# A change to a kernel

A Trainium2 kernel in raw Bass. Each change is traced through the code before it is run; then its result is given, and at the end why.

## The inputs

The reference program's inputs, by name, type and shape:

~~~text
L0_attn_x: float32 [1, 2048, 128]
L0_attn_W_dq: float32 [128, 32]
L0_attn_W_uq: float32 [32, 128]
L0_attn_W_dkv: float32 [128, 32]
L0_attn_W_uk: float32 [32, 128]
L0_attn_W_uv: float32 [32, 128]
L0_attn_W_o: float32 [128, 128]
L0_ffn_weight: float32 [128, 128]
L0_ffn_bias: float32 [128]
L0_ffn_delta_w: float32 [128, 4]
L0_ffn_delta_act: float32 [1]
L1_attn_w_qkv: float32 [128, 192]
L1_attn_w_o: float32 [128, 128]
L1_ffn_expert_sel: float32 [16, 128]
L1_ffn_keys: float32 [16, 128, 32]
L1_ffn_values: float32 [16, 32, 128]
L1_ffn_route_scale: float32 [1]
~~~

## The kernel

This version passes the check below. Parts that the changes do not touch are left out, as marked.

~~~python
from contextlib import ExitStack
import numpy as np
import concourse.bass as bass
from concourse import mybir
F32 = mybir.dt.float32
BF16 = mybir.dt.bfloat16
I32 = mybir.dt.int32
U32 = mybir.dt.uint32
ALU = mybir.AluOpType
ACT = mybir.ActivationFunctionType
AX = mybir.AxisListType
P = 128
D = 128
T = 2048
NT = T // P
CH = 4
NC = NT // CH
C = CH * P
H = 16
DK = D // H
QUAD = 4
NQ = H // QUAD
QKW = (H + NQ) * DK
E = 16
EH = 32
TOPK = 4
BLK = 32
NB = D // BLK
LORA = 32
SPLIT = 6 * DK
PAIR = 2 * SPLIT
MROWS = 3
SCALE = 1.0 / float(np.sqrt(DK))
MASKED = -1e30
LN_EPS = 1e-5
L2_EPS = 1e-10
TINY = 1e-30
ROUND = 1.5 * 2.0 ** 22
UNITS = sum(2 * j + 2 for j in range(NC))
EXPS = QUAD * UNITS
STEPS = [(slot, j) for slot in range(2) for j in range(NC)]
STAGED = 16 * 2 * QUAD
LEAD = 5
PREP0 = ["stats", "root_a", "quant", "quant_t", "quant_tc", "ffn", "add_ffn", "root", "norm", "norm_t", "norm_tc", "down", "down_c", "up",
         "split", "spill"]
ATT_OUT = ["att_t", "att_tc", "att_o", "add_att"]
FFN = ["root", "quant", "quant_t", "quant_tc", "ffn", "add_ffn"]
MOE = ["root", "norm", "norm_t", "norm_tc", "logits", "sigmoid", "gates", "experts", "add"]
PREP1 = ["root", "norm", "norm_t", "norm_tc", "qkv", "qkv_c", "square", "root_qk", "rope", "qk_t", "split", "spill"]
def staged(*parts):
    return [(tag, stage) for tag, stages in parts for stage in stages]
BETWEEN = staged(("out0", ATT_OUT), ("mid", FFN), ("moe0", MOE), ("prep1", PREP1))
AFTER = staged(("out1", ATT_OUT), ("moe1", MOE))
def skewed(stages):
    for slot in range(len(stages) + NC - 1):
        for c in range(NC):
            if 0 <= slot - c < len(stages):
                yield stages[slot - c], c
def unit_blocks(j, u):
    if u < 2 * j:
        return [(2 * u, 0, 0), (2 * u + 1, 0, C)]
    if u == 2 * j:
        return [(CH * j, 0, 0), (CH * j + 1, P, C)]
    return [(CH * j + 2, 2 * P, 0), (CH * j + 3, 3 * P, 2 * P)]
def unit_width(j, u):
    _, first, at = unit_blocks(j, u)[1]
    return at + C - first
def subunits(k):
    return [(u, h) for u in range(2 * STEPS[k][1] + 2) for h in range(QUAD)]
def at_step(k):
    return sum(len(subunits(a)) for a in range(k))
def ring_plan(i):
    last = at_step(len(STEPS))
    plan = [[] for _ in range(last + 2)]
    if i == 0:
        seq = []
        for k, (_, j) in enumerate(STEPS):
            for n in range(QUAD * CH * (j + 1)):
                if k >= 1 and n == 2:
                    seq.append(("rows", k - 1))
                seq.append(("max", k, n))
        seq.append(("rows", len(STEPS) - 1))
        at, done = 0, seq.index(("rows", 0)) + 1 + 5
        plan[0] = seq[:done]
        for k in range(1, len(STEPS)):
            until, target = at_step(k) - LEAD, seq.index(("rows", k)) + 1
            part = seq[done:target]
            for n in range(until - at):
                plan[at + n + 1] += part[len(part) * n // (until - at):len(part) * (n + 1) // (until - at)]
            at, done = until, target
    for k in range(len(STEPS)):
        plan[at_step(k + 1) + QUAD + 2 if k + 1 < len(STEPS) else last + 1].append(("out", k))
    return plan
PLAN = [ring_plan(i) for i in range(2)]
RING = [[entry for part in plan for entry in part] for plan in PLAN]
def ring_entries(i, n):
    first = sum(len(part) for part in PLAN[i][:n + 1])
    return range(first, first + len(PLAN[i][n + 1]))
def build(nc, x_in, w_dq, w_uq, w_dkv, w_uk, w_uv, w_o0, w_q4, b_q4, delta_w, delta_a, w_qkv, w_o1,
          sel_t, keys, values, route, rope, out):
    ctx = ExitStack()
    with ctx:
        def sb(name, shape, dt=F32):
            return ctx.enter_context(nc.sbuf_tensor(name, shape, dt))
        def sem(name):
            return ctx.enter_context(nc.semaphore(name))
        def sems(tag, names):
            return {n: sem(f"{tag}_{n}") for n in names}
        X = sb("X", [P, NT, D])
        Y = sb("Y", [P, NT, D])
        YT = sb("YT", [P, T])
# ... lines 112 to 125 left out
        ga = sb("ga", [P, 1])
        wqkv = sb("wqkv", [P, QKW + NQ * DK])
        selt = sb("selt", [P, E])
        keys_s = sb("keys_s", [P, E * EH])
# ... lines 130 to 133 left out
        ident = sb("ident", [P, P])
        identb = sb("identb", [P, P], BF16)
        tri = sb("tri", [P, 2, P])
        trib = sb("trib", [P, 2, P], BF16)
        amax = sb("amax", [P, NT])
        scale = sb("scale", [P, NT])
# ... lines 140 to 145 left out
        VN = sb("VN", [P, NT, D])
        qkv_s = sb("qkv_s", [P, NC, CH, QKW])
        ss = sb("ss", [P, NC, CH * (H + NQ)])
        QS = sb("QS", [P, 2, QUAD, T], BF16)
        KS = sb("KS", [P, 2, 2, T], BF16)
        VS = sb("VS", [P, 2, QUAD, NT, 32])
        PT = sb("PT", [P, 2, QUAD, 2 * C])
        OS = sb("OS", [P, 2, C])
        ON = sb("ON", [P, NT, D])
        rden = sb("rden", [P, 2, CH, QUAD])
        mxp = sb("mxp", [P, QUAD, CH, NC])
        negm = sb("negm", [P, QUAD, CH])
        mrest = sb("mrest", [P, QUAD, CH])
# ... lines 159 to 171 left out
        ST = [ctx.enter_context(nc.psum_tensor(f"ST{i}", [P, 2 * C], F32)) for i in range(2)]
        ST2 = ctx.enter_context(nc.psum_tensor("ST2", [P, 2 * C], F32))
        PS = [ctx.enter_context(nc.psum_tensor(f"PS{i}", [P, C], F32)) for i in range(2)]
        bank = [b[:, C * a:C * (a + 1)] for b in ST + [ST2] for a in range(2)] + [b[:, :] for b in PS]
        PO = PS[0]
        st_bufs = [ST, ST + [ST2]]
        ring_banks = [[bank[4], bank[5], bank[7]], [bank[7]]]
        scratch = nc.dram_tensor("split_scratch", [2, 6, P, T], BF16).ap()
        Q_SPILL = [(0, 3, 0, 0), (3, 2, 1, 0), (5, 1, 2, 0)]
        K_SPILL = [(0, 3, 0, 1), (3, 2, 0, 1), (5, 1, 0, 1)]
        s_x = [sem(f"x_loaded{c}") for c in range(NC)]
        s_w4 = sem("ffn_weight_loaded")
        s_w = sem("weights_loaded")
# ... lines 185 to 198 left out
        sem_of = {"out0": sems("out0", ATT_OUT), "out1": sems("out1", ATT_OUT), "mid": sems("mid", FFN + ["stats"]),
                  "moe0": sems("moe0", moe_names), "moe1": sems("moe1", moe_names), "prep1": p1}
        att = [sems(f"att{i}", ["staged0", "staged1", "v_staged", "st_ready", "exp_done", "pv_done", "po_ready", "po_copied",
                                "ring_ready", "ring_done", "mx_red", "mparts",
                                "m_staged0", "m_staged1", "rden"]) for i in range(2)]
        s_out = sem("output_stored")
        block = ctx.enter_context(nc.Block())
        def tiles(c):
            return slice(CH * c, CH * (c + 1))
        def chunk(c):
            return slice(C * c, C * (c + 1))
        def sums_copy(eng, copy, i, it, k):
            eng.wait_ge(att[i]["pv_done"], it * (2 * UNITS) + at_step(k + 1) // QUAD)
            if k >= 2:
                eng.wait_ge(att[i]["ring_ready"], it * len(RING[i]) + RING[i].index(("out", k - 2)) + 1)
            copy(OS[:, k % 2, :], PO[:, :]).then_inc(att[i]["po_copied"], 1)
        @block.sync
        def _(sp):
            xv = x_in.rearrange("b (t p) d -> p (b t) d", p=P)
            for dst, src in ((w4[:, :], w_q4), (dw[:, :], delta_w),
                             (da[:, :], delta_a.unsqueeze(0).broadcast_to([P, 1]))):
                sp.dma_start(dst, src).then_inc(s_w4, 16)
            for c in range(NC):
                sp.dma_start(X[:, tiles(c), :], xv[:, tiles(c), :]).then_inc(s_x[c], 16)
            for dst, src in (
                (bias[:, :], b_q4.unsqueeze(0)), (wdown[:, 0:LORA], w_dq), (wdown[:, LORA:2 * LORA], w_dkv),
                (wup[0:LORA, 0, :], w_uq), (wup[LORA:2 * LORA, 0, :], w_uk), (wup[LORA:2 * LORA, 1, :], w_uv),
# ... lines 226 to 229 left out
            ):
                sp.dma_start(dst, src).then_inc(s_w, 16)
            def spill(s, krows, c):
                sp.wait_ge(s["split"], c + 1)
                for a, n, rows in ((0, P, Q_SPILL), (1, krows, K_SPILL)):
                    for row, k, part, step in rows:
                        src = split[0:n, a, part:part + k, chunk(c)] if step else \
                            split[0:n, a, part, chunk(c)].unsqueeze(1).broadcast_to([n, k, C])
                        sp.dma_start(scratch[a, row:row + k, 0:n, chunk(c)].rearrange("s p t -> p s t"),
                                     src).then_inc(s["spill"], 16)
            def stage(i, g):
                slot = g % 2
                if g >= 2:
                    sp.wait_ge(att[i]["pv_done"], UNITS * (g - 1))
                for h in range(QUAD):
                    r0, pair = SPLIT * (h % 2), h // 2
                    q0 = (QUAD * g + h) * DK
                    k0 = q0 if i == 0 else g * DK
                    sp.dma_start(QS[r0:r0 + SPLIT, slot, h, :],
                                 scratch[0, :, q0:q0 + DK, :]).then_inc(att[i][f"staged{slot}"], 16)
                    sp.dma_start(KS[r0:r0 + SPLIT, slot, pair, :],
                                 scratch[1, :, k0:k0 + DK, :]).then_inc(att[i][f"staged{slot}"], 16)
            def stage_max(g, j):
                n = NC * g + j
                sp.wait_ge(att[0]["ring_done"], len(RING[0]) * (g // 2) + RING[0].index(("rows", n % len(STEPS))) + 1)
                for h in range(QUAD):
                    m = MROWS * CH
                    sp.dma_start(QS[PAIR:PAIR + MROWS, g % 2, h, chunk(j)],
                                 mrows[m * h:m * (h + 1), n % 2, :]).then_inc(att[0][f"m_staged{n % 2}"], 16)
            for c in range(NC):
                spill(a0, P, c)
            sp.wait_ge(a0["spill"], 16 * 6 * NC)
            sp.wait_ge(s_slots, 1)
            stage(0, 0)
            stage(0, 1)
            for g in range(NQ):
                for j in range(NC):
                    if g >= 1 and g + 1 < NQ and j == 1:
                        stage(0, g + 1)
                    stage_max(g, j)
            for c in range(NC):
                spill(p1, NQ * DK, c)
            sp.wait_ge(p1["spill"], 16 * 6 * NC)
            for g in range(NQ):
                stage(1, g)
            ov = out.rearrange("b (t p) d -> p (b t) d", p=P)
            for c in range(NC):
                sp.wait_ge(sem_of["moe1"]["add"], c + 1)
                sp.dma_start(ov[:, tiles(c), :], X[:, tiles(c), :]).then_inc(s_out, 16)
            sp.wait_ge(s_out, 16 * NC)
        @block.gpsimd
        def _(pool):
            nc.gpsimd.memset(ident[:, :], 0.0)
            nc.gpsimd.memset(tri[:, :, :], 0.0)
            nc.gpsimd.memset(ones[:, :], 1.0)
            nc.gpsimd.memset(mpad[:, :], 0.0)
            nc.gpsimd.iota(iota[:, :], pattern=[[1, E]], base=0, channel_multiplier=0,
                           allow_small_or_imprecise_dtypes=True).then_inc(s_setup, 1)
            pool.wait_ge(s_setup, 1)
            nc.gpsimd.affine_select(out=ident[:, :], in_=ident[:, :], compare_op=ALU.not_equal, fill=1.0,
                                    base=0, pattern=[[-1, P]], channel_multiplier=1).then_inc(s_masks, 1)
            nc.gpsimd.affine_select(out=tri[:, 0, :], in_=tri[:, 0, :], compare_op=ALU.is_ge, fill=MASKED,
                                    base=0, pattern=[[1, P]], channel_multiplier=-1).then_inc(s_masks, 1)
            nc.gpsimd.affine_select(out=tri[:, 1, :], in_=tri[:, 1, :], compare_op=ALU.is_ge, fill=MASKED,
                                    base=0, pattern=[[-1, P]], channel_multiplier=1).then_inc(s_masks, 1)
            nc.gpsimd.memset(VS[:, :, :, :, :], 1.0)
            nc.gpsimd.memset(QS[:, :, :, :], 0.0)
            nc.gpsimd.memset(KS[:, :, :, :], 1.0).then_inc(s_slots, 1)
            pool.wait_ge(s_slots, 1)
            def stage_v(i, g, slot):
                for h in range(QUAD):
                    v0 = g * (QUAD * DK) + h * DK if i == 0 else g * DK
                    nc.gpsimd.tensor_copy(VS[:, slot, h, :, 0:DK],
                                          VN[:, :, bass.ds(v0, DK)]).then_inc(att[i]["v_staged"], 1)
            for i, s in ((0, a0), (1, p1)):
                pool.wait_ge(s["v_c"] if i == 0 else s["qkv_c"], NC)
                for g in range(NQ):
                    if g >= 2:
                        pool.wait_ge(att[i]["pv_done"], UNITS * (g - 1))
                    stage_v(i, g, g % 2)
        @block.tensor
        def _(pe):
            mm = nc.tensor.matmul
            def transposes(src, b, s, before, name, c):
                pe.wait_ge(before, c + 1)
                if c >= 1:
                    pe.wait_ge(s[name + "c"], c)
                for t in range(CH):
                    last = nc.tensor.transpose(bank[b][:, P * t:P * (t + 1)], src(CH * c + t), ident[:, :])
                last.then_inc(s[name], 1)
            def quant_matmul(b, s, c):
                pe.wait_ge(s["quant_tc"], c + 1)
                if c == 0:
                    pe.wait_ge(s_w4t, 1)
                else:
                    pe.wait_ge(s["add_ffn"], c)
                for t in range(CH):
                    o = bank[b][:, P * t:P * (t + 1)]
                    n = CH * c + t
                    mm(o, YT[:, P * n:P * (n + 1)], w4t[:, :], start=True, stop=False)
                    last = mm(o, ones[:, :], bias[:, :], start=False, stop=True)
                last.then_inc(s["ffn"], 1)
            def att_out(i, stg, c):
# ... lines 333 to 335 left out
                if stg == "att_o":
# ... lines 337 to 339 left out
                    for t in range(CH):
                        n = CH * c + t
                        last = mm(bank[1][:, P * t:P * (t + 1)], YT[:, P * n:P * (n + 1)], wo[:, i, :],
                                  start=True, stop=True)
                    last.then_inc(s["att_o"], 1)
            def experts(s, stg, c):
                if stg == "norm_t":
                    transposes(lambda n: Y[:, n, :], 0, s, s["norm"], "norm_t", c)
                if stg == "logits":
                    pe.wait_ge(s["norm_tc"], c + 1)
                    if c >= 1:
                        pe.wait_ge(s["sigmoid"], c)
                    for t in range(CH):
                        n = CH * c + t
                        last = mm(bank[7][:, E * t:E * (t + 1)], YT[:, P * n:P * (n + 1)], selt[:, :],
                                  start=True, stop=True)
                    last.then_inc(s["logits"], 1)
                if stg == "experts":
                    def hidden(n):
                        if n >= 2:
                            pe.wait_ge(s["gated"], n - 1)
                        mm(bank[2 + n % 2], YT[:, P * n:P * (n + 1)], keys_s[:, :], start=True,
                           stop=True).then_inc(s["hidden"], 1)
                    def hidden_t(n):
                        pe.wait_ge(s["gated"], n + 1)
                        if n >= 2:
                            pe.wait_ge(s["hidden_tc"], n - 1)
                        for a in range(E * EH // P):
                            last = nc.tensor.transpose(bank[4 + n % 2][:, P * a:P * (a + 1)],
                                                       hid[:, n % 2, P * a:P * (a + 1)], ident[:, :])
                        last.then_inc(s["hidden_t"], 1)
                    def outs(n):
                        pe.wait_ge(s["hidden_tc"], n + 1)
                        for a in range(E * EH // P):
                            last = mm(bank[6][:, P * (n % CH):P * (n % CH + 1)], hidt[:, n % 2, P * a:P * (a + 1)],
                                      vals_s[:, a, :], start=(a == 0), stop=(a == E * EH // P - 1))
                        return last
                    if c >= 1:
                        pe.wait_ge(s["add"], c)
                    for t in range(CH + 2):
                        if t < CH:
                            hidden(CH * c + t)
                        if 1 <= t < CH + 1:
                            hidden_t(CH * c + t - 1)
                        if t >= 2:
                            last = outs(CH * c + t - 2)
                    last.then_inc(s["experts"], 1)
            def attention(i):
                s = att[i]
                rows = P if i == 0 else PAIR
                per = 2 * EXPS
                st = st_bufs[i]
                tile_cols = lambda t: slice(P * t, P * (t + 1))
                ring = len(RING[i])
                banks = ring_banks[i]
                def scores(it, k, u, h):
                    slot, j = STEPS[k]
                    n = at_step(k) + QUAD * u + h
                    if n >= len(st):
                        pe.wait_ge(s["exp_done"], it * per + (n - len(st) + 1))
                    if u == 0 and h == 0 and i == 0:
                        pe.wait_ge(s[f"m_staged{j % 2}"], it * (16 * QUAD * NC) + 16 * QUAD * (k // 2 + 1))
                    for kt, q0, at in unit_blocks(j, u):
                        diagonal = kt >= CH * j
                        w = C - q0
                        last = mm(st[n % len(st)][:, at:at + w], KS[0:rows, slot, h // 2, tile_cols(kt)],
                                  QS[0:rows, slot, h, C * j + q0:C * (j + 1)], start=True, stop=not diagonal)
                        if diagonal:
                            last = mm(st[n % len(st)][:, at:at + P], identb[:, :], trib[:, 0, :], start=False, stop=True)
                    last.then_inc(s["st_ready"], 1)
                def pv(it, k, u, a):
                    slot, j = STEPS[k]
                    v = at_step(k) // QUAD + u
                    if a == 0:
                        pe.wait_ge(s["exp_done"], it * per + QUAD * (v + 1))
                        if u == 0 and j == 0:
                            pe.wait_ge(s["v_staged"], it * (2 * QUAD) + QUAD * (slot + 1))
                        if u == 0 and k >= 1:
                            pe.wait_ge(s["po_copied"], it * len(STEPS) + k)
                    kt, q0, at = unit_blocks(j, u)[a]
                    w = C - q0
                    for h in range(QUAD):
                        last = mm(PO[32 * h:32 * (h + 1), q0:C], VS[:, slot, h, kt, :],
                                  PT[:, v % 2, h, at:at + w], start=(kt == 0), stop=(kt == CH * j + 3))
                    if a == 1:
                        last.then_inc(s["pv_done"], 1)
                def ring_entry(it, e):
                    kind, k = RING[i][e][0:2]
                    slot, j = STEPS[k]
                    to = banks[e % len(banks)]
                    if e >= len(banks):
                        pe.wait_ge(s["ring_done"], it * ring + (e - len(banks) + 1))
                    if kind == "out":
                        pe.wait_ge(s["po_copied"], it * len(STEPS) + k + 1)
                        for t in range(CH):
                            last = nc.tensor.transpose(to[:, tile_cols(t)], OS[:, k % 2, tile_cols(t)], ident[:, :])
                        last.then_inc(s["ring_ready"], 1)
                        return
                    if kind == "rows":
                        pe.wait_ge(s["mparts"], it * len(STEPS) + k + 1)
                        nc.tensor.transpose(to[:, 0:P // 2].bitcast(BF16), mpad[:, :],
                                            identb[:, :]).then_inc(s["ring_ready"], 1)
                        return
                    n = RING[i][e][2]
                    h, t, kc = n // (CH * (j + 1)), n // (j + 1) % CH, n % (j + 1)
                    if n == 0 and j == 0:
                        pe.wait_ge(s[f"staged{slot}"], it * STAGED + STAGED)
                    diagonal = kc == j
                    w = P * (t + 1) if diagonal else C
                    last = mm(to[:, 0:w], QS[0:PAIR, slot, h, tile_cols(CH * j + t)],
                              KS[0:PAIR, slot, h // 2, C * kc:C * kc + w], start=True, stop=not diagonal)
                    if diagonal:
                        last = mm(to[:, w - P:w], identb[:, :], trib[:, 1, :], start=False, stop=True)
                    last.then_inc(s["ring_ready"], 1)
                def body(it):
                    for e in ring_entries(i, -1):
                        ring_entry(it, e)
                    behind = None
                    for k, (slot, j) in enumerate(STEPS):
                        if i == 1 and j == 0:
                            pe.wait_ge(s[f"staged{slot}"], it * STAGED + STAGED)
                        for u, h in subunits(k):
                            scores(it, k, u, h)
                            if h % 2 == 1 and behind:
                                pv(it, *behind, h // 2)
                            for e in ring_entries(i, at_step(k) + QUAD * u + h):
                                ring_entry(it, e)
                            if h == QUAD - 1:
                                behind = (k, u)
                    for a in range(2):
                        pv(it, *behind, a)
                    for e in ring_entries(i, at_step(len(STEPS))):
                        ring_entry(it, e)
                    pe.wait_ge(s["ring_done"], it * ring + ring)
                with pe.Fori(0, NQ // 2) as it:
                    body(it)
            pe.wait_ge(s_w4q, 1)
            pe.wait_ge(s_masks, 3)
            nc.tensor.transpose(bank[7][:, 0:P], w4[:, :], ident[:, :]).then_inc(s_w4p, 1)
            pe.wait_ge(s_w, 16 * 14)
            pe.wait_ge(s_const, 2)
            for stg, c in skewed(PREP0):
                if stg == "quant_t":
                    transposes(lambda n: Y[:, n, :], 0, a0, a0["quant"], "quant_t", c)
                if stg == "ffn":
                    quant_matmul(1, a0, c)
                if stg == "norm_t":
                    transposes(lambda n: Y[:, n, :], 2, a0, a0["norm"], "norm_t", c)
                if stg == "down":
                    pe.wait_ge(a0["norm_tc"], c + 1)
                    if c >= 1:
                        pe.wait_ge(a0["down_c"], c)
                    mm(bank[3][0:2 * LORA, :], wdown[:, :], YT[:, chunk(c)], start=True,
                       stop=True).then_inc(a0["down"], 1)
                if stg == "up":
                    pe.wait_ge(a0["down_c"], c + 1)
                    if c >= 1:
                        pe.wait_ge(a0["split"], c)
                        pe.wait_ge(a0["v_c"], c)
                    mm(bank[4], wup[0:LORA, 0, :], ct[0:LORA, chunk(c)], start=True, stop=True)
                    mm(bank[5], wup[LORA:2 * LORA, 0, :], ct[LORA:2 * LORA, chunk(c)], start=True, stop=True)
                    for t in range(CH):
                        n = CH * c + t
                        last = mm(bank[6][:, P * t:P * (t + 1)], ct[LORA:2 * LORA, P * n:P * (n + 1)],
                                  wup[LORA:2 * LORA, 1, :], start=True, stop=True)
                    last.then_inc(a0["up"], 1)
            attention(0)
            for (part, stg), c in skewed(BETWEEN):
                if part == "out0":
                    att_out(0, stg, c)
                if part == "mid":
                    s = sem_of["mid"]
                    if stg == "quant_t":
                        if c == 0:
                            pe.wait_ge(sem_of["out0"]["att_tc"], NC)
                        transposes(lambda n: Y[:, n, :], 0, s, s["quant"], "quant_t", c)
                    if stg == "ffn":
                        if c == 0:
                            pe.wait_ge(sem_of["out0"]["add_att"], NC)
                        quant_matmul(1, s, c)
                if part == "moe0":
                    if stg == "norm_t" and c == 0:
                        pe.wait_ge(sem_of["mid"]["quant_tc"], NC)
                    experts(sem_of["moe0"], stg, c)
                if part == "prep1":
                    if stg == "norm_t":
                        if c == 0:
                            pe.wait_ge(sem_of["moe0"]["norm_tc"], NC)
                        transposes(lambda n: Y[:, n, :], 0, p1, p1["norm"], "norm_t", c)
                    if stg == "qkv":
                        pe.wait_ge(p1["norm_tc"], c + 1)
                        if c >= 1:
                            pe.wait_ge(p1["qkv_c"], c)
                        else:
                            pe.wait_ge(sem_of["moe0"]["gated"], NT)
                        w = QKW + NQ * DK
# ... lines 536 to 552 left out
            for (part, stg), c in skewed(AFTER):
                if part == "out1":
                    att_out(1, stg, c)
                else:
                    if stg == "norm_t" and c == 0:
                        pe.wait_ge(sem_of["out1"]["att_tc"], NC)
                    experts(sem_of["moe1"], stg, c)
        @block.scalar
        def _(act):
            def copy(dst, src):
                return nc.scalar.activation(dst, src, ACT.Copy)
            def root(s, c, before="stats", name="root"):
                act.wait_ge(s[before], c + 1)
                nc.scalar.activation(sd[:, tiles(c)], sd[:, tiles(c)], ACT.Sqrt).then_inc(s[name], 1)
            def copy_t(b, s, before, name, c):
                act.wait_ge(s[before], c + 1)
                copy(YT[:, chunk(c)], bank[b]).then_inc(s[name], 1)
            def first_parts(s, before, krows, c):
                act.wait_ge(s[before], c + 1)
                copy(split[:, 0, 0, chunk(c)], bank[4])
                copy(split[0:krows, 1, 0, chunk(c)], bank[5][0:krows, :]).then_inc(s["q1"], 1)
# ... lines 574 to 587 left out
            def attention(i):
                s = att[i]
                per = 2 * EXPS
                st = st_bufs[i]
                def body(it):
                    for k, (slot, j) in enumerate(STEPS):
                        for u, h in subunits(k):
                            n = at_step(k) + QUAD * u + h
                            v = n // QUAD
                            act.wait_ge(s["st_ready"], it * per + (n + 1))
                            if h == 0 and v >= 2:
                                act.wait_ge(s["pv_done"], it * (2 * UNITS) + (v - 1))
                            w = unit_width(j, u)
                            nc.scalar.activation(PT[:, v % 2, h, 0:w], st[n % len(st)][:, 0:w],
                                                 ACT.Exp, scale=SCALE).then_inc(s["exp_done"], 1)
                            if i == 0 and k >= 1 and (u, h) == (0, QUAD - 1):
                                sums_copy(act, copy, i, it, k - 1)
                    if i == 0:
                        sums_copy(act, copy, i, it, len(STEPS) - 1)
                    else:
                        act.wait_ge(s["pv_done"], it * (2 * UNITS) + 2 * UNITS)
                with act.Fori(0, NQ // 2) as it:
                    body(it)
# ... lines 611 to 669 left out
        def _(dve):
            chain = [0]
            def link(ins):
                chain[0] += 1
                ins.then_inc(s_dve, 1)
                dve.wait_ge(s_dve, chain[0])
            def stats(s, c, name="stats"):
                for n in range(CH * c, CH * (c + 1)):
                    last = nc.vector.bn_stats(stat[:, n, :], X[:, n, :])
                link(last)
                for n in range(CH * c, CH * (c + 1)):
                    last = nc.vector.bn_aggr(mv[:, n, :], stat[:, n, :])
                link(last)
                nc.vector.tensor_scalar(sd[:, tiles(c)], mv[:, tiles(c), 1], LN_EPS, None, ALU.add).then_inc(s[name], 1)
            def norm(s, c, before="root"):
                dve.wait_ge(s[before], c + 1)
                link(nc.vector.reciprocal(rstd[:, tiles(c)], sd[:, tiles(c)]))
                for n in range(CH * c, CH * (c + 1)):
                    last = nc.vector.tensor_scalar(Y[:, n, :], X[:, n, :], mv[:, n, 0:1], rstd[:, n:n + 1],
                                                   ALU.subtract, ALU.mult)
                return last
# ... lines 691 to 708 left out
            def quant_norm(s, c, before="root"):
                link(norm(s, c, before))
                quantise(Y[:, tiles(c), :].rearrange("p t d -> p (t d)"), CH * NB,
                         ga[:, 0:1].broadcast_to([P, CH * NB])).then_inc(s["quant"], 1)
                dve.wait_ge(s["quant"], c + 1)
            def add(s, before, b, factor, c):
                dve.wait_ge(s[before], c + 1)
                x = X[:, tiles(c), :].rearrange("p t d -> p (t d)")
                return nc.vector.scalar_tensor_tensor(out=x, in0=bank[b], scalar=factor, in1=x,
                                                      op0=ALU.mult, op1=ALU.add)
            def other_parts(s, krows, c):
                dve.wait_ge(s["q1"], c + 1)
                for a, n in ((0, P), (1, krows)):
                    part = lambda k: split[0:n, a, k, chunk(c)]
                    r = rest[0:n, a, :]
                    link(nc.vector.tensor_tensor(r, bank[4 + a][0:n, :], part(0), ALU.subtract))
                    link(nc.vector.tensor_copy(part(1), r))
                    last = nc.vector.tensor_tensor(part(2), r, part(1), ALU.subtract)
                    if a == 0:
                        link(last)
                last.then_inc(s["split"], 1)
            def experts(s, stg, c):
                if stg == "norm":
                    norm(s, c).then_inc(s["norm"], 1)
                if stg == "gates":
                    dve.wait_ge(s["sigmoid"], c + 1)
                    for n in range(CH * c, CH * (c + 1)):
                        last = nc.vector.max(top[:, n, :], prob[:, n, :])
                    link(last)
                    for n in range(CH * c, CH * (c + 1)):
# ... lines 739 to 747 left out
                    link(nc.vector.tensor_reduce(gs, g, AX.X, ALU.add))
                    link(nc.vector.tensor_scalar(gs, gs, 1e-9, None, ALU.max))
                    link(nc.vector.reciprocal(gs, gs))
                    link(nc.vector.tensor_scalar(gs, gs, route_s[:, 0:1], None, ALU.mult))
# ... lines 752 to 754 left out
                if stg == "experts":
                    for t in range(CH):
                        n = CH * c + t
                        dve.wait_ge(s["hidden"], n + 1)
                        if n >= 2:
                            dve.wait_ge(s["hidden_t"], n - 1)
                        h = bank[2 + n % 2].rearrange("p (e h) -> p e h", e=E)
                        nc.vector.scalar_tensor_tensor(
                            out=hid[:, n % 2, :].rearrange("p (e h) -> p e h", e=E), in0=h, scalar=0.0,
                            in1=gate[:, n, :].unsqueeze(2).broadcast_to([P, E, EH]), op0=ALU.max,
                            op1=ALU.mult).then_inc(s["gated"], 1)
                if stg == "add":
                    add(s, "experts", 6, 0.5, c).then_inc(s["add"], 1)
                    dve.wait_ge(s["add"], c + 1)
            def attention(i):
                s = att[i]
                ring = len(RING[i])
                banks = ring_banks[i]
                def ring_entry(it, e):
                    kind, k = RING[i][e][0:2]
                    slot, j = STEPS[k]
                    src = banks[e % len(banks)]
                    if kind == "out":
                        if i == 1:
                            sums_copy(dve, nc.vector.tensor_copy, i, it, k)
                        dve.wait_ge(s["ring_ready"], it * ring + (e + 1))
                        out_norm(it, k, src)
                    elif kind == "rows":
                        if k >= 2:
                            dve.wait_ge(s[f"m_staged{k % 2}"], it * (16 * QUAD * NC) + 16 * QUAD * (k // 2))
                        dve.wait_ge(s["ring_ready"], it * ring + (e + 1))
                        nc.vector.tensor_copy(mrows[:, k % 2, :], src[:, 0:P // 2].bitcast(BF16)[
                            0:QUAD * MROWS * CH, :]).then_inc(s["ring_done"], 1)
                    else:
                        n = RING[i][e][2]
                        h, t, kc = n // (CH * (j + 1)), n // (j + 1) % CH, n % (j + 1)
                        w = P * (t + 1) if kc == j else C
                        dve.wait_ge(s["ring_ready"], it * ring + (e + 1))
                        nc.vector.tensor_reduce(mxp[:, h, t, kc:kc + 1], src[:, 0:w], AX.X,
                                                ALU.max).then_inc(s["ring_done"], 1)
                        if n == QUAD * CH * (j + 1) - 1:
                            dve.wait_ge(s["ring_done"], it * ring + (e + 1))
                            row_max(it, k, j)
                def row_max(it, k, j):
                    r = 4 * len(STEPS)
                    nc.vector.tensor_reduce(negm[:, :, :], mxp[:, :, :, 0:j + 1], AX.X, ALU.max,
                                            negate=True).then_inc(s["mx_red"], 1)
                    dve.wait_ge(s["mx_red"], it * r + (4 * k + 1))
                    nc.vector.tensor_copy(mparts[:, :, 0, :], negm[:, :, :]).then_inc(s["mx_red"], 1)
                    dve.wait_ge(s["mx_red"], it * r + (4 * k + 2))
                    nc.vector.tensor_tensor(mrest[:, :, :], negm[:, :, :], mparts[:, :, 0, :],
                                            ALU.subtract).then_inc(s["mx_red"], 1)
                    dve.wait_ge(s["mx_red"], it * r + (4 * k + 3))
                    nc.vector.tensor_copy(mparts[:, :, 1, :], mrest[:, :, :]).then_inc(s["mx_red"], 1)
                    dve.wait_ge(s["mx_red"], it * r + (4 * k + 4))
                    nc.vector.tensor_tensor(mparts[:, :, 2, :], mrest[:, :, :], mparts[:, :, 1, :],
                                            ALU.subtract).then_inc(s["mparts"], 1)
                def out_norm(it, k, src):
                    slot, j = STEPS[k]
                    o = src.rearrange("p (t h w) -> p t h w", t=CH, h=QUAD)
                    nc.vector.reciprocal(rden[:, k % 2, :, :], o[:, :, :, DK]).then_inc(s["rden"], 1)
                    dve.wait_ge(s["rden"], it * len(STEPS) + (k + 1))
                    dst = ON[:, tiles(j), bass.ds(it * (2 * QUAD * DK) + slot * (QUAD * DK), QUAD * DK)].rearrange(
                        "p t (h d) -> p t h d", h=QUAD)
                    nc.vector.tensor_tensor(dst, o[:, :, :, 0:DK],
                                            rden[:, k % 2, :, :].unsqueeze(3).broadcast_to([P, CH, QUAD, DK]),
                                            ALU.mult).then_inc(s["ring_done"], 1)
                def body(it):
                    for n in range(-1, at_step(len(STEPS)) + 1):
                        for e in ring_entries(i, n):
                            ring_entry(it, e)
                with dve.Fori(0, NQ // 2) as it:
                    body(it)
            dve.wait_ge(s_masks, 3)
            nc.vector.tensor_copy(identb[:, :], ident[:, :]).then_inc(s_const, 1)
            nc.vector.tensor_copy(trib[:, :, :], tri[:, :, :]).then_inc(s_const, 1)
            dve.wait_ge(s_w4, 16 * 3)
            dve.wait_ge(s_g, 1)
            quantise(w4[:, :], NB, gw[:, :]).then_inc(s_w4q, 1)
            dve.wait_ge(s_w4q, 1)
            for stg, c in skewed(PREP0):
# ... lines 836 to 849 left out
            attention(0)
            for (part, stg), c in skewed(BETWEEN):
                if stg == "add_att":
                    s = sem_of["out0"]
# ... lines 854 to 858 left out
                if stg == "add_ffn":
# ... lines 860 to 862 left out
                    stats(sem_of["moe0"], c)
                if part == "moe0":
                    experts(sem_of["moe0"], stg, c)
                    if stg == "add":
                        stats(p1, c)
                if part == "prep1" and stg == "norm":
                    norm(p1, c).then_inc(p1["norm"], 1)
                if stg == "square":
# ... lines 871 to 877 left out
                if stg == "rope":
                    heads = H + NQ
                    dve.wait_ge(p1["root_qk"], c + 1)
                    link(nc.vector.tensor_scalar(ss[:, c, :], ss[:, c, :], L2_EPS, None, ALU.add))
# ... lines 882 to 907 left out
_OUT = (1, T, D)
def rope_table():
    half = DK // 2
    inv = (np.float32(1.0) / np.float32(10000.0) ** (np.arange(half, dtype=np.float32) / np.float32(half))).astype(np.float32)
    ang = np.arange(T, dtype=np.float32)[:, None] * inv[None, :]
    cos, sin = np.cos(ang.astype(np.float64)), np.sin(ang.astype(np.float64))
    return np.stack([np.concatenate([cos, cos], 1), np.concatenate([-sin, sin], 1)], 1).astype(np.float32)
def kernel(L0_attn_x, L0_attn_W_dq, L0_attn_W_uq, L0_attn_W_dkv, L0_attn_W_uk, L0_attn_W_uv, L0_attn_W_o,
# ... lines 916 to 930 left out
    args = [nc.dram_tensor(k, v.shape, mybir.dt.from_np(v.dtype), kind="ExternalInput").ap()
            for k, v in arrays.items()]
    args.append(nc.dram_tensor("out_x", _OUT, F32, kind="ExternalOutput").ap())
# ... lines 934 to 937 left out
~~~

## The check

Each version is built for the chip and then run in the instruction-level simulator with its race detector on. The run must end, and the outputs must be finite and agree with the reference within bounds. A version can fail by a data race, a semaphore race, a deadlock, NaN or inf, wrong values, a read of memory that it has not written, or a refusal by the build. The simulator fills memory that was never written with NaN and refuses most reads of bytes that still belong to an earlier tile.

## Change 1, to the kernel above

~~~diff
--- before.py
+++ after.py
@@ -40,7 +40,8 @@
 EXPS = QUAD * UNITS
 STEPS = [(slot, j) for slot in range(2) for j in range(NC)]
 STAGED = 16 * 2 * QUAD
-LEAD = 5
+LEAD = 7
+AHEAD = 32
 PREP0 = ["stats", "root_a", "quant", "quant_t", "quant_tc", "ffn", "add_ffn", "root", "norm", "norm_t", "norm_tc", "down", "down_c", "up",
          "split", "spill"]
 ATT_OUT = ["att_t", "att_tc", "att_o", "add_att"]
@@ -74,25 +75,35 @@
     plan = [[] for _ in range(last + 2)]
     if i == 0:
         seq = []
-        for k, (_, j) in enumerate(STEPS):
-            for n in range(QUAD * CH * (j + 1)):
+        for k in range(len(STEPS) + 2):
+            for n in range(QUAD * CH * (STEPS[k % len(STEPS)][1] + 1)):
                 if k >= 1 and n == 2:
                     seq.append(("rows", k - 1))
                 seq.append(("max", k, n))
-        seq.append(("rows", len(STEPS) - 1))
-        at, done = 0, seq.index(("rows", 0)) + 1 + 5
-        plan[0] = seq[:done]
-        for k in range(1, len(STEPS)):
-            until, target = at_step(k) - LEAD, seq.index(("rows", k)) + 1
-            part = seq[done:target]
+        lead = seq.index(("rows", 0)) + 1 + AHEAD
+        period = seq.index(("rows", len(STEPS))) - seq.index(("rows", 0))
+        plan[0] = seq[:lead]
+        due = {at_step(k) - LEAD: seq.index(("rows", k)) + 1 for k in range(1, len(STEPS) + 1)}
+        due[last] = lead + period
+        at, done = 0, lead
+        while due:
+            until = max(due, key=lambda n: (due[n] - done) / (n - at))
+            part = seq[done:due[until]]
             for n in range(until - at):
                 plan[at + n + 1] += part[len(part) * n // (until - at):len(part) * (n + 1) // (until - at)]
-            at, done = until, target
+            at, done = until, due[until]
+            due = {n: target for n, target in due.items() if n > until}
     for k in range(len(STEPS)):
         plan[at_step(k + 1) + QUAD + 2 if k + 1 < len(STEPS) else last + 1].append(("out", k))
     return plan
 PLAN = [ring_plan(i) for i in range(2)]
 RING = [[entry for part in plan for entry in part] for plan in PLAN]
+RING_LOOP = [len(RING[i]) - len(PLAN[i][0]) for i in range(2)]
+def ring_count(i, entry, it=0):
+    return it * RING_LOOP[i] + RING[i].index(entry) + 1
+def rows_count(n):
+    it = max(n - 1, 0) // len(STEPS)
+    return ring_count(0, ("rows", n - it * len(STEPS)), it)
 def ring_entries(i, n):
     first = sum(len(part) for part in PLAN[i][:n + 1])
     return range(first, first + len(PLAN[i][n + 1]))
@@ -210,7 +221,7 @@
         def sums_copy(eng, copy, i, it, k):
             eng.wait_ge(att[i]["pv_done"], it * (2 * UNITS) + at_step(k + 1) // QUAD)
             if k >= 2:
-                eng.wait_ge(att[i]["ring_ready"], it * len(RING[i]) + RING[i].index(("out", k - 2)) + 1)
+                eng.wait_ge(att[i]["ring_ready"], ring_count(i, ("out", k - 2), it))
             copy(OS[:, k % 2, :], PO[:, :]).then_inc(att[i]["po_copied"], 1)
         @block.sync
         def _(sp):
@@ -243,7 +254,7 @@
                     sp.wait_ge(att[i]["pv_done"], UNITS * (g - 1))
                 for h in range(QUAD):
                     r0, pair = SPLIT * (h % 2), h // 2
-                    q0 = (QUAD * g + h) * DK
+                    q0 = (QUAD * (g % NQ) + h) * DK
                     k0 = q0 if i == 0 else g * DK
                     sp.dma_start(QS[r0:r0 + SPLIT, slot, h, :],
                                  scratch[0, :, q0:q0 + DK, :]).then_inc(att[i][f"staged{slot}"], 16)
@@ -251,7 +262,7 @@
                                  scratch[1, :, k0:k0 + DK, :]).then_inc(att[i][f"staged{slot}"], 16)
             def stage_max(g, j):
                 n = NC * g + j
-                sp.wait_ge(att[0]["ring_done"], len(RING[0]) * (g // 2) + RING[0].index(("rows", n % len(STEPS))) + 1)
+                sp.wait_ge(att[0]["ring_done"], rows_count(n))
                 for h in range(QUAD):
                     m = MROWS * CH
                     sp.dma_start(QS[PAIR:PAIR + MROWS, g % 2, h, chunk(j)],
@@ -264,9 +275,12 @@
             stage(0, 1)
             for g in range(NQ):
                 for j in range(NC):
-                    if g >= 1 and g + 1 < NQ and j == 1:
+                    if g >= 1 and j == 2:
                         stage(0, g + 1)
                     stage_max(g, j)
+            stage_max(NQ, 0)
+            sp.wait_ge(att[0]["m_staged0"], 16 * QUAD * (NQ * NC // 2 + 1))
+            sp.wait_ge(att[0]["staged0"], STAGED * (NQ // 2 + 1))
             for c in range(NC):
                 spill(p1, NQ * DK, c)
             sp.wait_ge(p1["spill"], 16 * 6 * NC)
@@ -390,23 +404,24 @@
                 per = 2 * EXPS
                 st = st_bufs[i]
                 tile_cols = lambda t: slice(P * t, P * (t + 1))
-                ring = len(RING[i])
+                ring = RING_LOOP[i]
                 banks = ring_banks[i]
-                def scores(it, k, u, h):
+                def scores(it, k, u, h, a):
                     slot, j = STEPS[k]
                     n = at_step(k) + QUAD * u + h
-                    if n >= len(st):
+                    if n >= len(st) and a == 0:
                         pe.wait_ge(s["exp_done"], it * per + (n - len(st) + 1))
-                    if u == 0 and h == 0 and i == 0:
+                    if (u, h, a) == (0, 0, 0) and i == 0:
                         pe.wait_ge(s[f"m_staged{j % 2}"], it * (16 * QUAD * NC) + 16 * QUAD * (k // 2 + 1))
-                    for kt, q0, at in unit_blocks(j, u):
-                        diagonal = kt >= CH * j
-                        w = C - q0
-                        last = mm(st[n % len(st)][:, at:at + w], KS[0:rows, slot, h // 2, tile_cols(kt)],
-                                  QS[0:rows, slot, h, C * j + q0:C * (j + 1)], start=True, stop=not diagonal)
-                        if diagonal:
-                            last = mm(st[n % len(st)][:, at:at + P], identb[:, :], trib[:, 0, :], start=False, stop=True)
-                    last.then_inc(s["st_ready"], 1)
+                    kt, q0, at = unit_blocks(j, u)[a]
+                    diagonal = kt >= CH * j
+                    w = C - q0
+                    last = mm(st[n % len(st)][:, at:at + w], KS[0:rows, slot, h // 2, tile_cols(kt)],
+                              QS[0:rows, slot, h, C * j + q0:C * (j + 1)], start=True, stop=not diagonal)
+                    if diagonal:
+                        last = mm(st[n % len(st)][:, at:at + P], identb[:, :], trib[:, 0, :], start=False, stop=True)
+                    if a == 1:
+                        last.then_inc(s["st_ready"], 1)
                 def pv(it, k, u, a):
                     slot, j = STEPS[k]
                     v = at_step(k) // QUAD + u
@@ -425,7 +440,7 @@
                         last.then_inc(s["pv_done"], 1)
                 def ring_entry(it, e):
                     kind, k = RING[i][e][0:2]
-                    slot, j = STEPS[k]
+                    slot, j = STEPS[k % len(STEPS)]
                     to = banks[e % len(banks)]
                     if e >= len(banks):
                         pe.wait_ge(s["ring_done"], it * ring + (e - len(banks) + 1))
@@ -443,7 +458,7 @@
                     n = RING[i][e][2]
                     h, t, kc = n // (CH * (j + 1)), n // (j + 1) % CH, n % (j + 1)
                     if n == 0 and j == 0:
-                        pe.wait_ge(s[f"staged{slot}"], it * STAGED + STAGED)
+                        pe.wait_ge(s[f"staged{slot}"], it * STAGED + STAGED * (k // len(STEPS) + 1))
                     diagonal = kc == j
                     w = P * (t + 1) if diagonal else C
                     last = mm(to[:, 0:w], QS[0:PAIR, slot, h, tile_cols(CH * j + t)],
@@ -452,17 +467,25 @@
                         last = mm(to[:, w - P:w], identb[:, :], trib[:, 1, :], start=False, stop=True)
                     last.then_inc(s["ring_ready"], 1)
                 def body(it):
-                    for e in ring_entries(i, -1):
-                        ring_entry(it, e)
                     behind = None
                     for k, (slot, j) in enumerate(STEPS):
                         if i == 1 and j == 0:
                             pe.wait_ge(s[f"staged{slot}"], it * STAGED + STAGED)
                         for u, h in subunits(k):
-                            scores(it, k, u, h)
+                            entries = ring_entries(i, at_step(k) + QUAD * u + h)
+                            first = len(entries) // 3 if h % 2 else len(entries) // 2
+                            second = len(entries) - len(entries) // 3 if h % 2 else len(entries)
+                            if h % 2 and len(entries) == 2:
+                                first, second = 0, 1
+                            scores(it, k, u, h, 0)
+                            for e in entries[:first]:
+                                ring_entry(it, e)
+                            scores(it, k, u, h, 1)
+                            for e in entries[first:second]:
+                                ring_entry(it, e)
                             if h % 2 == 1 and behind:
                                 pv(it, *behind, h // 2)
-                            for e in ring_entries(i, at_step(k) + QUAD * u + h):
+                            for e in entries[second:]:
                                 ring_entry(it, e)
                             if h == QUAD - 1:
                                 behind = (k, u)
@@ -470,9 +493,13 @@
                         pv(it, *behind, a)
                     for e in ring_entries(i, at_step(len(STEPS))):
                         ring_entry(it, e)
-                    pe.wait_ge(s["ring_done"], it * ring + ring)
+                    if i == 1:
+                        pe.wait_ge(s["ring_done"], it * ring + ring)
+                for e in ring_entries(i, -1):
+                    ring_entry(0, e)
                 with pe.Fori(0, NQ // 2) as it:
                     body(it)
+                pe.wait_ge(s["ring_done"], len(RING[i]) + ring * (NQ // 2 - 1))
             pe.wait_ge(s_w4q, 1)
             pe.wait_ge(s_masks, 3)
             nc.tensor.transpose(bank[7][:, 0:P], w4[:, :], ident[:, :]).then_inc(s_w4p, 1)
@@ -768,11 +795,11 @@
                     dve.wait_ge(s["add"], c + 1)
             def attention(i):
                 s = att[i]
-                ring = len(RING[i])
+                ring = RING_LOOP[i]
                 banks = ring_banks[i]
                 def ring_entry(it, e):
                     kind, k = RING[i][e][0:2]
-                    slot, j = STEPS[k]
+                    slot, j = STEPS[k % len(STEPS)]
                     src = banks[e % len(banks)]
                     if kind == "out":
                         if i == 1:
@@ -819,8 +846,10 @@
                     nc.vector.tensor_tensor(dst, o[:, :, :, 0:DK],
                                             rden[:, k % 2, :, :].unsqueeze(3).broadcast_to([P, CH, QUAD, DK]),
                                             ALU.mult).then_inc(s["ring_done"], 1)
+                for e in ring_entries(i, -1):
+                    ring_entry(0, e)
                 def body(it):
-                    for n in range(-1, at_step(len(STEPS)) + 1):
+                    for n in range(at_step(len(STEPS)) + 1):
                         for e in ring_entries(i, n):
                             ring_entry(it, e)
                 with dve.Fori(0, NQ // 2) as it:
~~~

### Trace

1. Hunks in order.
- Constants: `LEAD` 5→7, new `AHEAD = 32`.
- `ring_plan(0)`: `seq` runs over `len(STEPS) + 2` steps. A prologue of `lead` entries goes in `plan[0]` and the rest is spread by `due`, with `due[last] = lead + period`.
- `RING_LOOP`, `ring_count`, `rows_count`: new semaphore arithmetic for `ring_done`/`ring_ready`.
- `sums_copy`, `stage_max`: wait values.
- `stage`: `g % NQ`, so g=4 is legal. The SP loop issues `stage(0, g + 1)` at j==2, adds `stage_max(NQ, 0)` and two closing waits.
- PE: `scores` is split by block `a`, ring entries are interleaved, the prologue is outside `Fori`, and the end-of-body `ring_done` wait stays only for i==1. One wait follows the loop.
- DVE: the prologue is outside `Fori`, and `ring` becomes `RING_LOOP`.

2. Sizes. UNITS=2+4+6+8=20. Steps hold 8, 16, 24, 32 subunits, so at_step(0..8)=0, 8, 24, 48, 80, 88, 104, 128, 160, and last=160. Max entries per step are `QUAD * CH * (j + 1)` = 16, 32, 48, 64.

3. Positions in `seq`, for k=0..9. The starts are k=0:0, k=1:16, k=2:49, k=3:98, k=4:163, k=5:180, k=6:213, k=7:262, k=8:327, k=9:344. rows 0 is at 18, rows 1 at 51, rows 7 at 329, rows 8 at 346. The max entries total 160+160+16+32=368 and there are 9 rows entries, so len(seq)=377.

4. The plan. lead=18+1+32=51 and period=346-18=328. due = {1:52, 17:101, 41:166, 73:183, 81:216, 97:265, 121:330, 153:347, 160:379}.
- From (0,51): rate 17 gives 50/17=2.94, 41 gives 2.80, so 17 is chosen.
- From (17,101): 41 gives 2.71, chosen.
- From (41,166): 121 gives 164/80=2.05, chosen.
- From (121,330): 153 gives 17/32 and 160 gives 49/39, so 160 is chosen.

The last part is `seq[330:379]`, but `seq` ends at 377. Does Python raise? A slice clips silently, so the part has 47 entries, not 49.

5. What is missing? The prologue stops at index 50, that is (max,2,0) and (max,2,1). The loop starts with rows 1 and (max,2,2), and ends at (max,9,31). The matching entries of the next trip would be (max,10,0) and (max,10,1), which do not exist. In trip it=1, mxp[:,0,0,0:2] for step 2 therefore still holds what k=9 wrote. The stale maximum only shifts the softmax, and numerator and sum share that shift, so by itself it need not change values much. Its weight is left open.

6. Loop length. 326 entries from `seq` plus 8 outs make RING_LOOP[0]=334, and len(RING[0])=385. PE and DVE both use 334, and `ring_count` uses it too, so counts agree. The untruncated value would be 336, a multiple of 3. 334 mod 3 is 1.

7. Does bank rotation survive the back edge? `to = banks[e % len(banks)]` with banks [bank4, bank5, bank7] uses the local e. Trip 0 runs e=51..384. Entry 384 is ("out",7), since `plan[161]` is last, and 384%3=0, so it uses bank4. Trip 1 begins again at e=51, and 51%3=0: bank4 again.

8. The wait of that first entry is `ring_done >= it * ring + (e - len(banks) + 1)` = 334+49 = 383. After trip 0 all 385 entries (0..384) have been issued. A count of 383 leaves entries 383 and 384 unfinished. Entry 384 is the one in bank4.

9. Does another line order them? Before e=51, PE in trip 1 runs `scores(..., a=0)` at n=0, which waits m_staged0 >= 256+64. That depends on rows 8, done earlier in trip 0, not on out 7. Next, subunit 0 has 50//17=2 entries; h=0 gives first=1, so e=51 is issued. It is rows 1 and waits mparts >= 8+1+1=10, raised by row_max of k=9, which DVE runs before out 7. The end-of-body wait `ring_done >= it * ring + ring` is now under `if i == 1`. `po_copied` was met before the transposes of entry 384, which says nothing about DVE's read of them. Nothing remains.

10. The other side: DVE's `out_norm(it, 7, src)` waits ring_ready, does `reciprocal` from `o[:, :, :, DK]`, waits rden, then a `tensor_tensor` reading `o[:, :, :, 0:DK]`; ring_done rises only there. PE meanwhile can write `to[:, 0:P // 2]` of bank4 with the `mpad` transpose. The Trainium skill, PSUM page, says a TensorE write and a VectorE read of one bank and quadrant together are a collision that hardware does not arbitrate. This is met at the first back edge.

11. Entry e=52 uses bank5 and waits 384, last bank5 user 382: ordered. Entry e=53 uses bank7 and waits 385: ordered.

12. rows 1 in trip 1 skips the `k >= 2` m_staged wait. Is mrows[:,1] still being read by the DMA of n=7? DVE's preceding out 7 follows exp of step 7, whose scores waited m_staged1. Closed.

13. Staging. rows_count(9) gives it=1, rows 1; rows_count(16) gives it=1, rows 8. Both exist. `stage(0, 2)` follows stage_max(1,1) and waits pv_done 20. The k=8 maxima then wait staged0 >= 256, reachable because rows 5 (index 215) lies well ahead of index 327. No cycle. `stage(0, 4)` waits pv_done 60, and its q0 wraps to 0, inside scratch. The closing waits are 16·4·9=576 and 128·3=384, both matching the increments.

14. Split `scores`: block a=1 never clears a live sum, because each block's diagonal mask matmul follows directly, and `st_ready` rises only after a=1. Ring entries between use banks 4, 5, 7, not ST. Closed. For i=1 the prologue is empty and RING_LOOP=8, with its end wait kept.

15. Forecast. Counts agree, so no deadlock is expected. The clipped slice makes the loop length 334, bank rotation breaks at the back edge, and bank4 is written by PE while DVE's read of out 7 is unordered. The race detector should report that before any effect of the stale maxima on values.

Verdict before the run: it fails with a data race (chance of passing: 4 in 100).

### Result

The version failed with a data race.

~~~text
PsumBankConflict: PSUM bank conflict (core 0): PE WRITE(ST2) and the earlier DVE READ(ST2) both use PSUM bank 4, partitions 0-31, and nothing orders them: the earlier instruction is DVE instruction #645 and engine PE is only synchronized with DVE instructions through #643.
Prior Instruction I-9495 : DVE TensorTensor out=[dt.float32@ON_set:R[DVE_tmp_9500][[2048, 128], [128, 4], [1, 32]]] in=[dt.float32@ST2_set:[[1024, 128], [32, 16], [1, 8]], dt.float32@rden_set+16:[[32, 128], [1, 16], [0, 8]]] op=AluOpType.mult  update:S[att0_ring_done]++1
Current Instruction I-657 :  PE Matmult wait:S[att0_mparts]>=R[PE_tmp_654] out=[dt.bfloat16@ST2_set:[[2048, 128], [1, 128]]] in=[dt.bfloat16@identb_set:[[128, 128], [1, 128]], dt.bfloat16@mpad_set:[[128, 128], [1, 128]]] start_tensor_calc=True stop_tensor_calc=True is_transpose=True tile_size=(128, 128) tile_position=(0, 0)  update:S[att0_ring_ready]++1
~~~

## Trying a fix

Steps 4 to 10 found it: DVE #645 is out 7's `ON` multiply, I-657 the rows 1 `mpad` transpose in ST2's bank 4, with PE synchronized only through #643. `seq` must supply the two clipped entries, restoring both 336 and the missing maxima; a longer wait alone would not.

~~~diff
--- before.py
+++ after.py
@@ -76,5 +76,5 @@
     if i == 0:
         seq = []
-        for k in range(len(STEPS) + 2):
+        for k in range(len(STEPS) + 3):
             for n in range(QUAD * CH * (STEPS[k % len(STEPS)][1] + 1)):
                 if k >= 1 and n == 2:
~~~

`seq[330:379]` now ends with (max,10,0) and (max,10,1), so the loop has 336 entries, a multiple of 3. Trip 1's e=51 waits for 385, which covers entry 384, the last user of bank 4. The (max,10) pair reads the staged slot 0 and fills what (max,2,2) continues from. Counts follow `RING_LOOP`; the closing wait becomes 723. A hidden order fault in the overlapped trips is the remaining risk, judged small. Chance of passing: 90 in 100.

The patched version passed the check.

The run confirms that with the two entries supplied, the check finds no race and nothing behind it; the patched version was not run on a chip. The patch cures the fault and gives up nothing of the change. Supplying the two entries is not the only way: `AHEAD = 30` would also fit the slice, with `lead` 49 and target 377, but it was not run. The removed end-of-body wait would not order the pair as it was written: with `ring = RING_LOOP[i]` it asks only for 334 of the 385 counts after trip 0. Counted as `len(RING[i]) + it * ring` it would, but PE would drain the ring on every trip and the maxima would stay missing.

## Why change 1 failed

Where banks go by a local index and the loop has no drain, its length must be a multiple of the number of banks when each wait reaches back one rotation; otherwise some wait must cover the last user of each bank. This follows from `banks[e % len(banks)]` and the `ring_done` count. Before the change, the wait ending `body` drained the ring on every trip. The Trainium skill's PSUM page says such an overlap gives an error and wrong reads, so a chip is exposed too; the timing there is not run.

The trace in hindsight. The forecast was right. Steps 4 and 6 to 9 decided it, and they hold.

The result confirms that no other wait orders the pair. It does not settle step 5's second fault, the missing `("max", 10, 0)` and `("max", 10, 1)`, whose effect on values was not run alone. The patched version lacks that fault too: those two are the last entries of its loop before `("out", 7)`, and the next trip goes on with `("rows", 1)` and `("max", 2, 2)`.

To carry over. When a software-pipelined loop carries a buffer rotation over its back edge with no drain, count the entries per trip, slices past a list's end included. Check that, for each buffer, the waits before its first entry in a trip cover its last user in the trip before; where each wait reaches back one rotation, a count that is a multiple of the number of buffers gives this.
